# A change to a kernel

A Trainium2 kernel in Tile for eight cores. Each change is traced through the code before it is run; then its result is given, and at the end why.

## The inputs

From the reference program:

~~~python
kernel_name = 'mk_seq_preln_d1_jaxref_r8_77fbf1'
_drawn_inputs = setup_float32
def setup_float32(seed: int=0):
    np.random.seed(seed)
    _w = jnp.asarray
    def _L0_attn_setup():
        import jax, jax.numpy as jnp
        import numpy as np
        N_HEADS = 16
        key = jax.random.key(0)
        ks = jax.random.split(key, 9)
        B, S, D = (2, 256, 256)
        s = 0.02
        return {'X': jax.random.normal(ks[0], (B, S, D), jnp.float32), 'Wq': jax.random.normal(ks[1], (D, D), jnp.float32) * s, 'bq': jax.random.normal(ks[2], (D,), jnp.float32) * s, 'Wk': jax.random.normal(ks[3], (D, D), jnp.float32) * s, 'bk': jax.random.normal(ks[4], (D,), jnp.float32) * s, 'Wv': jax.random.normal(ks[5], (D, D), jnp.float32) * s, 'bv': jax.random.normal(ks[6], (D,), jnp.float32) * s, 'Wo': jax.random.normal(ks[7], (D, D), jnp.float32) * s, 'bo': jax.random.normal(ks[8], (D,), jnp.float32) * s}
    _L0_attn_in = _L0_attn_setup()
    def _L0_ffn_setup():
        import jax, jax.numpy as jnp
        import numpy as np
        K_TOP = 2
        key = jax.random.key(0)
        k0, k1, k2 = jax.random.split(key, 3)
        B, S, D, E, F = (4, 256, 256, 8, 256)
        x = jax.random.normal(k0, (B, S, D), dtype=jnp.float32)
        Wr = jax.random.normal(k1, (D, E), dtype=jnp.float32) * 0.02
        We = jax.random.normal(k2, (E, D, F), dtype=jnp.float32) * 0.02
        be = jnp.zeros((E, F), dtype=jnp.float32)
        return {'x': x, 'Wr': Wr, 'We': We, 'be': be}
    _L0_ffn_in = _L0_ffn_setup()
    _d = {'L0_attn_X': _L0_attn_in['X'], 'L0_attn_Wq': _L0_attn_in['Wq'], 'L0_attn_bq': _L0_attn_in['bq'], 'L0_attn_Wk': _L0_attn_in['Wk'], 'L0_attn_bk': _L0_attn_in['bk'], 'L0_attn_Wv': _L0_attn_in['Wv'], 'L0_attn_bv': _L0_attn_in['bv'], 'L0_attn_Wo': _L0_attn_in['Wo'], 'L0_attn_bo': _L0_attn_in['bo'], 'L0_ffn_Wr': _L0_ffn_in['Wr'], 'L0_ffn_We': _L0_ffn_in['We'], 'L0_ffn_be': _L0_ffn_in['be']}
    _x0 = _d['L0_attn_X']
    _d['L0_attn_X'] = jax.random.normal(jax.random.fold_in(jax.random.key(0), 1), (1, 2048, 256), dtype=_x0.dtype)
    del _x0
    return _d
def setup_float32(seed=0):
    import zlib
    import numpy as np
    out = dict(_drawn_inputs(seed))
    spreads = {'L0_ffn_be': (0.0, 0.1)}
    factors = {'L0_attn_Wq': 8.0,
     'L0_attn_bq': 8.0,
     'L0_attn_Wk': 8.0,
     'L0_attn_bk': 8.0,
     'L0_attn_Wv': 4.347,
     'L0_attn_bv': 2.722}
    for name, (base, spread) in spreads.items():
        noise = np.random.default_rng([zlib.crc32(name.encode()), seed]).standard_normal(out[name].shape)
        drawn = base * np.exp(spread * noise) if base else spread * noise
        out[name] = jnp.asarray(drawn.astype(out[name].dtype))
    for name, factor in factors.items():
        out[name] = (out[name] * factor).astype(out[name].dtype)
    return out
def setup_inputs():
    return {k: jnp.asarray(v).astype(jnp.bfloat16) for k, v in setup_float32(0).items()}
~~~

## The kernel

This version passes the check below.

~~~python
import math
from concourse import bass, mybir
from concourse.libnrt import CoreAddress, get_dma_mask_from_physical, logical_to_physical_core_id
F32 = mybir.dt.float32
BF16 = mybir.dt.bfloat16
F16 = mybir.dt.float16
I32 = mybir.dt.int32
ACT = mybir.ActivationFunctionType
ALU = mybir.AluOpType
S, D, H, DH, E = 2048, 256, 16, 16, 8
P = 128
EPS = 1e-5
NEG = -1.0e9
SHIFT = 45.0
DEN_LO, DEN_HI = 1.2e-32, 1.0e33
SAFE = P
def input_shard_spec():
    return {}
def kernel(tc, ins, outs):
    nc = tc.nc
    X = ins["L0_attn_X"][0]
    out = outs[0]
    Wq, Wk, Wv, Wo = (ins["L0_attn_W" + n][:] for n in "qkvo")
    bq, bv, bo = (ins["L0_attn_b" + n][:] for n in "qvo")
    Wr, We, be = (ins["L0_ffn_" + n][:] for n in ("Wr", "We", "be"))
    with (
        tc.sbuf_pool(name="const", bufs=1) as cp,
        tc.sbuf_pool(name="work", bufs=2) as wp,
        tc.psum_pool(name="sc", bufs=2) as scp,
        tc.psum_pool(name="oa", bufs=1) as oap,
        tc.psum_pool(name="wk", bufs=2) as wkp,
    ):
        with tc.manual_schedule():
            body(tc, nc, X, out, (Wq, Wk, Wv, Wo), (bq, bv, bo), (Wr, We, be), cp, wp, scp, oap, wkp)
def body(tc, nc, X, out, attn_w, attn_b, ffn, cp, wp, scp, oap, wkp):
    Wq, Wk, Wv, Wo = attn_w
    bq, bv, bo = attn_b
    Wr, We, be = ffn
    V, A, G, T, SP = nc.vector, nc.scalar, nc.gpsimd, nc.tensor, nc.sync
    A.preload_act_table_set("natural_log_exp_and_others")
    xq = [cp.tile([P, D], BF16, name=f"xq{t}") for t in range(2)]
    xk = [cp.tile([P, 4, D], BF16, name="xk0")]
    xs = {n: cp.tile([P, D], BF16, name="xs" + n) for n in ("near", "far")}
    w_sb = {n: cp.tile([P, 2, D], BF16, name=f"w{n}") for n in "qkvo"}
    bqc = cp.tile([P, 2], BF16, name="bqc")
    bvb = cp.tile([P, D], BF16, name="bvb")
    boT = cp.tile([P, 2], BF16, name="boT")
    bo_z = cp.tile([P, D], BF16, name="bo_z")
    wr_sb = cp.tile([P, 2, E], BF16, name="wr_sb")
    we_sb = cp.tile([P, 2, E, D], BF16, name="we_sb")
    be_sb = cp.tile([2 * E, D], BF16, name="be_sb")
    sel = cp.tile([2 * E, E, P], F16, name="sel")
    G.memset(be_sb[:], 0.0)
    Xk = X.rearrange("(q j p) d -> q p j d", q=4, p=P)
    Xq = X.rearrange("(t p c) d -> c t p d", t=2, c=8)
    def wsrc(w):
        return w.rearrange("(a p) d -> p a d", p=P)
    A.dma_start(out=w_sb["q"][:], in_=wsrc(Wq))
    A.dma_start(out=xk[0][:, 0, :], in_=Xk[0][:, 0, :])
    A.dma_start(out=w_sb["k"][:], in_=wsrc(Wk))
    pid = SP.partition_id()
    SP.dma_start(out=xq[0][:], in_=Xq[bass.ds(pid, 1)][0, 0])
    SP.dma_start(out=xk[0][:, 1:4, :], in_=Xk[0][:, 1:4, :])
    SP.dma_start(out=bqc[:], in_=bq.rearrange("(a p) -> p a", p=P))
    SP.dma_start(out=xs["near"][:], in_=X[bass.ds(pid * 64 + S // 4, P), :])
    SP.dma_start(out=w_sb["v"][:], in_=wsrc(Wv))
    SP.dma_start(out=xq[1][:], in_=Xq[bass.ds(pid, 1)][0, 1])
    SP.dma_start(out=bvb[:], in_=bv.partition_broadcast(P))
    SP.dma_start(out=xs["far"][:], in_=X[bass.ds(pid * P + S // 2, P), :])
    SP.dma_start(out=w_sb["o"][:], in_=wsrc(Wo))
    SP.dma_start(out=boT[:], in_=bo.rearrange("(a p) -> p a", p=P))
    SP.dma_start(out=wr_sb[:], in_=Wr.rearrange("(a p) e -> p a e", p=P))
    SP.dma_start(out=be_sb[0:E], in_=be)
    for a in range(2):
        SP.dma_start(out=we_sb[:, a], in_=We.rearrange("e (a p) f -> a p e f", p=P)[a])
    warm = cp.tile([P, 512], BF16, name="warm")
    G.memset(warm[:], 0.0)
    identf = cp.tile([P, P], F16, name="identf")
    identb = cp.tile([P, P], BF16, name="identb")
    for t in (identb, identf):
        G.memset(t[:], 0.0)
        G.affine_select(out=t[:], in_=t[:], compare_op=ALU.not_equal, fill=1.0, base=0,
                        pattern=[[-1, P]], channel_multiplier=1)
    epst = cp.tile([P, 1], F32, name="epst")
    mhalf = cp.tile([P, 1], F32, name="mhalf")
    half = cp.tile([P, 1], F32, name="half")
    for tile, value in ((epst, EPS), (mhalf, -0.5), (half, 0.5)):
        G.memset(tile[:], value)
    hsel = cp.tile([P, 4, 1], F32, name="hsel")
    G.memset(hsel[:], 1.0)
    for h in range(2):
        sl = slice(64 * h, 64 * h + 64)
        G.affine_select(out=hsel[sl], in_=hsel[sl], compare_op=ALU.is_ge, fill=0.0, base=0,
                        pattern=[[-16, 4], [0, 1]], channel_multiplier=1)
        G.affine_select(out=hsel[sl], in_=hsel[sl], compare_op=ALU.is_ge, fill=0.0, base=15,
                        pattern=[[16, 4], [0, 1]], channel_multiplier=-1)
    bqf = cp.tile([P, 2], F32, name="bqf")
    W0 = P + 8
    mt = cp.tile([P, W0], F32, name="mt")
    kind = cp.tile([P, P], BF16, name="kind")
    qind = cp.tile([P, 4, 16], BF16, name="qind")
    G.memset(mt[:], 0.0)
    G.memset(qind[:], 0.0)
    for h in range(2):
        sl = slice(64 * h, 64 * h + 64)
        G.affine_select(out=mt[sl], in_=mt[sl], compare_op=ALU.is_ge, fill=NEG, base=7,
                        pattern=[[-1, W0]], channel_multiplier=8)
        G.affine_select(out=qind[sl], in_=qind[sl], compare_op=ALU.not_equal, fill=1.0, base=0,
                        pattern=[[0, 4], [-1, 16]], channel_multiplier=1)
    gpid = G.partition_id()
    G.tensor_copy(out=kind[:], in_=mt[:, bass.ds(7 - gpid, P)])
    G.tensor_copy(out=bqf[:], in_=bqc[:])
    vp = [cp.tile([P, 4, H, 32], BF16, name="vp0")]
    kT_own = {n: cp.tile([P, 2, P], F16, name="kT_own_" + n) for n in xs}
    vp_own = {n: cp.tile([P, H, 32], BF16, name="vp_own_" + n) for n in xs}
    kT_all = {n: cp.tile([P, 8, 2 * P], F16, name="kT_all_" + n) for n in xs}
    vp_all = {n: cp.tile([P, 8, H * 32], BF16, name="vp_all_" + n) for n in xs}
    kT_of = {n: t[:].rearrange("p j (c k) -> p j c k", c=2) for n, t in kT_all.items()}
    vp_of = {n: t[:].rearrange("p j (h d) -> p j h d", d=32) for n, t in vp_all.items()}
    for views in (kT_of, vp_of):
        views["near"] = views["near"].rearrange("p (j two) a b -> p j two a b", two=2)[:, :, 0]
    mine = [cp.tile([P, D], BF16, name=f"mine{t}") for t in range(2)]
    every = [cp.tile([P, 7, D], BF16, name=f"every{t}") for t in range(2)]
    V.memset(vp[0][:, :, :, 16:32], 1.0)
    row0 = cp.tile([P, P], BF16, name="row0")
    ones = cp.tile([P, 1], F16, name="ones")
    G.memset(ones[:], 1.0)
    ok = [cp.tile([P, 4, 4, 1], F16, name=f"ok{t}") for t in range(2)]
    flag = [cp.tile([1, 1], I32, name=f"flag{t}") for t in range(2)]
    wT = {n: cp.tile([P, 2, D], BF16, name=f"wT{n}") for n in "qkvo"}
    def transpose_w(n, eng, early=False):
        if early:
            ps = scp.tile([P, 2, 2, D], BF16, name="sc")[:, 0]
        else:
            ps = wkp.tile([P, 2, D], BF16, name="wk")[:]
        for a in range(2):
            for b in range(2):
                T.transpose(ps[:, b, a * P:(a + 1) * P], w_sb[n][:, a, b * P:(b + 1) * P], identb[:])
        evac(eng, wT[n][:], ps)
    def evac(eng, dst, src):
        if eng is A:
            A.copy(out=dst, in_=src)
        else:
            V.tensor_copy(out=dst, in_=src)
    def stats(*pairs):
        sts = [wp.tile([P, 6], F32, name="st1", bufs=8) for _ in pairs]
        for st, (_, src) in zip(sts, pairs):
            V.bn_stats(out=st[:], in_=src)
        for st, (dst, _) in zip(sts, pairs):
            V.bn_aggr(out=dst, in_=st[:])
    class Norm:
        def __init__(self, n, name):
            self.mv = cp.tile([P, n, 2], F32, name="mv" + name)
            self.r = cp.tile([P, n], F32, name="r" + name)
            self.nm = cp.tile([P, n], F32, name="n" + name)
        def rstd_part(self, lo, hi):
            r = self.r[:, lo:hi]
            G.tensor_scalar(out=r, in0=self.mv[:, lo:hi, 1], scalar1=EPS, scalar2=None, op0=ALU.add)
            G.tensor_tensor(out=r, in0=r, in1=mhalf[:].to_broadcast([P, hi - lo]), op=ALU.pow)
        def nmr(self):
            G.tensor_tensor(out=self.nm[:], in0=self.mv[:, :, 0], in1=self.r[:], op=ALU.mult)
            G.tensor_scalar(out=self.nm[:], in0=self.nm[:], scalar1=-1.0, scalar2=None, op0=ALU.mult)
        def rstd(self, eng=G):
            if eng is G:
                self.rstd_part(0, self.mv.shape[1])
            else:
                A.activation(self.r[:], self.mv[:, :, 1], ACT.Ln, bias=epst[:, 0:1])
                A.activation(self.r[:], self.r[:], ACT.Exp, scale=-0.5)
        def apply(self, eng, i, dst, src):
            if eng is G:
                G.tensor_scalar(out=dst, in0=src, scalar1=self.r[:, i:i + 1], scalar2=self.nm[:, i:i + 1],
                                op0=ALU.mult, op1=ALU.add)
            else:
                eng.tensor_scalar(out=dst, in0=src, scalar1=self.mv[:, i, 0:1], scalar2=self.r[:, i:i + 1],
                                  op0=ALU.subtract, op1=ALU.mult)
    n_first = Norm(2, "f")
    n_k1 = Norm(1, "k01")
    n_k0 = Norm(2, "k0")
    n_q1 = Norm(1, "q1")
    n_own = {n: Norm(1, n) for n in xs}
    xqh = [cp.tile([P, D], F16, name=f"xqh{t}") for t in range(2)]
    xqT = [cp.tile([P, 2, P], F16, name=f"xqT{t}") for t in range(2)]
    qz = [[cp.tile([P, 4, P], F16, name=f"qz{t}{ch}") for ch in range(2)] for t in range(2)]
    def q_T(t):
        ps = wkp.tile([P, 2, P], F16, name="wk")
        for b in range(2):
            T.transpose(ps[:, b, :], xqh[t][:, b * P:(b + 1) * P], identf[:])
        V.tensor_copy(out=xqT[t][:], in_=ps[:])
    def q_proj(t):
        ps = wkp.tile([P, 2, 1, P], F32, name="wk")
        for ch in range(2):
            for b in range(2):
                T.matmul(ps[:, ch, 0, :], lhsT=wT["q"][:, b, ch * P:(ch + 1) * P], rhs=xqT[t][:, b, :],
                         start=(b == 0), stop=(b == 1))
        return ps
    def q_pad(t, ch, ps):
        V.scalar_tensor_tensor(
            out=qz[t][ch][:], in0=ps[:, ch].to_broadcast([P, 4, P]), scalar=bqf[:, ch:ch + 1],
            in1=hsel[:].to_broadcast([P, 4, P]), op0=ALU.add, op1=ALU.mult)
    xh = [[cp.tile([P, D], F16, name=f"xh{j}") for j in range(4 * q, 4 * q + 4)] for q in range(1)]
    xT = [cp.tile([P, 2, 4 * P], F16, name=f"xT{q}") for q in range(1)]
    kT = [cp.tile([P, 2, 4 * P], F16, name=f"kT{q}") for q in range(1)]
    def key_T(q, lo, hi, eng=V):
        n = hi - lo
        ps = wkp.tile([P, 2, n * P], F16, name="wk")
        for i in range(n):
            for b in range(2):
                T.transpose(ps[:, b, i * P:(i + 1) * P], xh[q][lo + i][:, b * P:(b + 1) * P], identf[:])
        evac(eng, xT[q][:, :, lo * P:hi * P], ps[:])
    def key_k(q, ch, lo=0, hi=4, eng=V):
        chs = [ch] if ch is not None else [0, 1]
        n = hi - lo
        ps = wkp.tile([P, len(chs), n * P], F32, name="wk")
        for i, c in enumerate(chs):
            for b in range(2):
                T.matmul(ps[:, i], lhsT=wT["k"][:, b, c * P:(c + 1) * P], rhs=xT[q][:, b, lo * P:hi * P],
                         start=(b == 0), stop=(b == 1))
        evac(eng, kT[q][:, chs[0]:chs[-1] + 1, lo * P:hi * P], ps[:])
    def key_v(q, lo, hi):
        n = hi - lo
        ps = wkp.tile([P, n, H, DH], F32, name="wk")
        for i in range(n):
            for b in range(2):
                T.matmul(ps[:, i], lhsT=xT[q][:, b, (lo + i) * P:(lo + i + 1) * P], rhs=wT["v"][:, b, :],
                         start=(b == 0), stop=(b == 1))
        V.tensor_tensor(
            out=vp[q][:, lo:hi, :, 0:16], in0=ps[:],
            in1=bvb[:].rearrange("p (o h d) -> p o h d", o=1, d=DH).to_broadcast([P, n, H, DH]), op=ALU.add)
    xh_own = {n: cp.tile([P, D], F16, name="xh_own_" + n) for n in xs}
    xT_own = {n: cp.tile([P, 2, P], F16, name="xT_own_" + n) for n in xs}
    def own_stats(n):
        stats((n_own[n].mv[:, 0, :], xs[n][:]))
        n_own[n].rstd()
        G.memset(vp_own[n][:, :, 16:32], 1.0)
    def own_norm(n):
        n_own[n].apply(V, 0, xh_own[n][:], xs[n][:])
    def own_T(n):
        ps = wkp.tile([P, 2, P], F16, name="wk")
        for b in range(2):
            T.transpose(ps[:, b, :], xh_own[n][:, b * P:(b + 1) * P], identf[:])
        V.tensor_copy(out=xT_own[n][:], in_=ps[:])
    def own_k(n):
        ps = wkp.tile([P, 2, P], F32, name="wk")
        for c in range(2):
            for b in range(2):
                T.matmul(ps[:, c], lhsT=wT["k"][:, b, c * P:(c + 1) * P], rhs=xT_own[n][:, b, :],
                         start=(b == 0), stop=(b == 1))
        V.tensor_copy(out=kT_own[n][:], in_=ps[:])
    def own_v(n):
        ps = wkp.tile([P, H, DH], F32, name="wk")
        for b in range(2):
            T.matmul(ps[:], lhsT=xT_own[n][:, b, :], rhs=wT["v"][:, b, :], start=(b == 0), stop=(b == 1))
        V.tensor_tensor(out=vp_own[n][:, :, 0:16], in0=ps[:], in1=bvb[:].rearrange("p (h d) -> p h d", d=DH),
                        op=ALU.add)
    spin_ps = []
    def spin(n, width=512):
        ps = spin_ps[-1]
        for _ in range(n * 512 // width):
            T.matmul(ps[:, 0:width], lhsT=warm[:, 0:P], rhs=warm[:, 0:width], start=True, stop=True,
                     skip_group_check=True)
    def keep_warm(n, tile):
        for _ in range(n):
            T.matmul(tile[:, 2:4], lhsT=warm[:, 0:P], rhs=warm[:, 0:256].rearrange("p (a b) -> p a b", a=2),
                     start=False, stop=True, skip_group_check=True)
    spin_ps.append(oap.tile([P, 4, P], F32, name="oacc1")[:].rearrange("p a b -> p (a b)"))
    spin(5, 64)
    stats((n_first.mv[:, 1, :], xk[0][:, 0, :]))
    transpose_w("q", A, True)
    stats((n_first.mv[:, 0, :], xq[0][:]))
    n_first.rstd(A)
    transpose_w("k", A, True)
    stats((n_k1.mv[:, 0, :], xk[0][:, 1, :]))
    n_k1.rstd()
    n_k1.nmr()
    n_k1.apply(G, 0, xh[0][1][:], xk[0][:, 1, :])
    spin(2, 128)
    n_first.apply(V, 0, xqh[0][:], xq[0][:])
    n_first.apply(V, 1, xh[0][0][:], xk[0][:, 0, :])
    stats((n_k0.mv[:, 0, :], xk[0][:, 2, :]))
    q_T(0)
    key_T(0, 0, 1, A)
    stats((n_k0.mv[:, 1, :], xk[0][:, 3, :]))
    n_k0.rstd()
    spin(2, 128)
    ps_q = q_proj(0)
    q_pad(0, 0, ps_q)
    key_k(0, None, 0, 1, A)
    q_pad(0, 1, ps_q)
    G.memset(bo_z[:], 0.0)
    G.memset(row0[:], 0.0)
    G.memset(row0[0:1, :], 1.0)
    SP.dma_start(out=bo_z[0:1, :], in_=bo.unsqueeze(0))
    spin(2, 128)
    cen = cp.tile([P, 2, D], BF16, name="cen")
    ov = out[0].rearrange("(t p c) d -> t p c d", t=2, c=8)
    opened = {}
    colls = {
        "keys": tc.collective(replica_groups=[list(range(8))], sems=2,
                              shared_outs=[d[n][:] for n in xs for d in (kT_all, vp_all)]),
        "rows": tc.collective(replica_groups=[list(range(8))], sems=2, shared_outs=[e[:] for e in every]),
    }
    def open_coll(name):
        opened[name] = colls[name].__enter__()
    def close_coll(name):
        colls[name].__exit__(None, None, None)
    def zero_slots(t):
        G.memset(every[t][:], 0.0)
    increments = {n: 0 for n in xs}
    def share_k(n):
        cc = opened["keys"]
        increments[n] += cc.remote_dma_broadcast_einops(
            kT_all[n][:], kT_own[n][:].rearrange("p c k -> p (c k)"), remote_sem=cc.sems[n == "far"],
            repeat="R p f -> S p R f")
    def share_v(n):
        cc = opened["keys"]
        increments[n] += cc.remote_dma_broadcast_einops(
            vp_all[n][:], vp_own[n][:].rearrange("p h d -> p (h d)"), remote_sem=cc.sems[n == "far"],
            repeat="R p f -> S p R f")
    def receive(n):
        cc = opened["keys"]
        cc.wait_inc(cc.sems[n == "far"], increments[n], acquire=[kT_all[n][:], vp_all[n][:]])
    def centering():
        G.memset(cen[:], -1.0 / D)
        for a in range(2):
            G.affine_select(out=cen[:, a], in_=cen[:, a], compare_op=ALU.not_equal, fill=1.0 - 1.0 / D, base=P * a,
                            pattern=[[-1, D]], channel_multiplier=1)
    def selectors():
        G.memset(sel[:], 0.0)
        G.affine_select(out=sel[:], in_=sel[:], compare_op=ALU.not_equal, fill=1.0, base=-E,
                        pattern=[[-1, E], [0, P]], channel_multiplier=1)
    def send(t):
        cc = opened["rows"]
        for arm in tc.SwitchCoreId([mybir.EngineType.Pool], n=128):
            rank = arm.logical % 8
            base = arm.logical - rank
            dst = logical_to_physical_core_id(base, arm.node_id_4)
            if rank:
                peer = CoreAddress.from_physical(dst)
                cc.remote_dma(
                    every[t][:, rank - 1, :], mine[t][:], remote_sem=cc.sems[t], pid=peer.pnc,
                    routing_id=peer.rid, dma_engine_mask=get_dma_mask_from_physical(arm.pa.phys, dst))
            else:
                cc.wait_entry_barrier(synchronizes=[every[t][:]])
                inc = 0
                for r in range(1, 8):
                    src = logical_to_physical_core_id(base + r, arm.node_id_4)
                    inc += get_dma_mask_from_physical(src, dst).bit_count()
                cc.wait_inc(cc.sems[t], inc, acquire=[every[t][:]])
    oacc = [oap.tile([P, 4, P], F32, name=f"oacc{t}") for t in range(2)]
    def head_of(g, m):
        return (g // 2) * 8 + 2 * m + (g % 2)
    def one(t, j):
        w = P - max(16 * j - P * t, 0)
        return [(t, j, w, (0, 1))] if w <= 64 else [(t, j, w, (0,)), (t, j, w, (1,))]
    def mix(*blocks):
        return [u for b in blocks for u in b]
    units = mix(*[one(0, j) for j in range(4)], *[one(1, j) for j in range(3)])
    units += mix(*[one(0, j) for j in range(4, 8)], one(1, 3), *[one(1, j) for j in (4, 5, 6, 7, 8, 9, 10, 11, 14, 15, 12, 13)])
    n_u = len(units)
    ptiles = {}
    def scores(u):
        t, j, w, chs = units[u]
        q, jj = divmod(j, 4)
        diag = j >= 8 * t
        ps = scp.tile([P, 2, 512], F32, name="sc")
        for ci, ch in enumerate(chs):
            for rt in range(2):
                rows = slice(64 * rt, 64 * rt + 64)
                o = ps[:, rt, ci * 4 * w:(ci + 1) * 4 * w].rearrange("p (a w) -> p a w", w=w)
                if j < 4:
                    keys = kT[0][rows, ch, jj * P:(jj + 1) * P]
                else:
                    keys = kT_of["near"][rows, j - 4, ch, :] if j < 8 else kT_of["far"][rows, j - 8, ch, :]
                T.matmul(o, lhsT=keys, rhs=qz[t][ch][rows, :, P - w:P],
                         start=(ci == 0), stop=not diag, skip_group_check=True)
                if diag:
                    T.matmul(o[:, :, 0:16], lhsT=kind[rows, :], rhs=qind[rows, :, :],
                             start=False, stop=True, skip_group_check=True)
        units_ps[u] = ps
        if u >= 2:
            exps(u)
    units_ps = {}
    def exps(u):
        t, j, w, chs = units[u]
        ps = units_ps.pop(u)
        n = len(chs)
        pt = wp.tile([P, 2, 4 * n * w], BF16, name="pt", bufs=12)
        A.activation(pt[:], ps[:, :, 0:4 * n * w], ACT.Exp, scale=0.25, bias=-SHIFT)
        ptiles[u] = pt
    started = set()
    def pv(u):
        t, j, w, chs = units[u]
        q, jj = divmod(j, 4)
        pt = ptiles.pop(u)
        if j < 4:
            vals = vp[0][:, j]
        else:
            vals = vp_of["near"][:, j - 4] if j < 8 else vp_of["far"][:, j - 8]
        for ci, ch in enumerate(chs):
            for gi in range(2):
                for m in range(4):
                    rt, a = m // 2, 2 * (m % 2) + gi
                    key = (t, m)
                    lo = ci * 4 * w + a * w
                    T.matmul(oacc[t][32 * m:32 * m + 32, 2 * ch + gi, P - w:P],
                             lhsT=vals[:, head_of(2 * ch + gi, m), :], rhs=pt[:, rt, lo:lo + w],
                             start=key not in started, stop=True, skip_group_check=True)
                    started.add(key)
    class Tail:
        def __init__(self, t, tag=""):
            self.t = t
            self.tag = tag
            mk = lambda shape, dt, name: cp.tile(shape, dt, name=f"{name}_{t}{tag}")
            self.tr = {}
            self.oT = mk([P, 2, P], BF16, "oT")
            self.x2 = mk([P, D], F32, "x2")
            self.mv = mk([P, 2], F32, "mv")
            self.rs = mk([P, 1], F32, "rs")
            self.sd = mk([P, 1], F32, "sd")
            self.ve = mk([P, 1], F32, "ve")
            self.x2T = mk([P, 2, P], F16, "x2T")
            self.mx = mk([P, 8], F32, "mx")
            self.sub = mk([P, E + 6], F32, "sub")
            self.top = mk([P, 8], F32, "top")
            self.rep = mk([P, E + 6], F32, "rep")
            G.memset(self.sub[:, E:E + 6], 1.0)
            G.memset(self.top[:, 2:8], 1.0)
            self.el = mk([P, E], F32, "el")
            self.num = mk([P, E], F32, "num")
            self.ng = 2 * E if not t and not tag else E
            self.numS = mk([P, self.ng], F16, "numS")
            self.den = mk([P, 1], F32, "den")
            self.rd = mk([P, 1], F32, "rd")
            self.gT = mk([self.ng, P], F16, "gT")
        def norm(self, b0, b1, tr=None):
            t, n = self.t, b1 - b0
            given = tr is not None
            if not given:
                tr = cp.tile([P, 4, n, 32], F32, name=f"tr{t}{b0}")
            rec = cp.tile([P, 4, n, 1], F32, name=f"rec{t}{b0}{self.tag}")
            on = cp.tile([P, 2, n, 2, 16], BF16, name=f"on{t}{b0}{self.tag}")
            if given:
                pass
            elif n == 4:
                V.transpose(out=tr[:].rearrange("p g b r -> p (g b r)"),
                            in_=oacc[t][:].rearrange("p g q -> p (g q)"))
            else:
                V.transpose(out=tr[:].rearrange("p g b r -> p g (b r)"), in_=oacc[t][:, :, 32 * b0:32 * b1])
            V.reciprocal(out=rec[:], in_=tr[:, :, :, 16:17])
            self.tr[b0] = tr
            for gp in range(2):
                V.tensor_tensor(
                    out=on[:, gp].rearrange("p b g d -> p g b d"), in0=tr[:, 2 * gp:2 * gp + 2, :, 0:16],
                    in1=rec[:, 2 * gp:2 * gp + 2].to_broadcast([P, 2, n, 16]), op=ALU.mult)
            if n == 4:
                V.transpose(out=self.oT[:].rearrange("p g q -> p (g q)"),
                            in_=on[:].rearrange("p h b g d -> p (h b g d)"))
            else:
                V.transpose(out=self.oT[:, :, 32 * b0:32 * b1], in_=on[:].rearrange("p h b g d -> p h (b g d)"))
        def check(self, b0, b1):
            den = self.tr[b0][:, :, :, 16:17]
            dst = ok[self.t][:, :, b0:b1]
            V.scalar_tensor_tensor(out=dst, in0=den, scalar=DEN_HI, in1=den, op0=ALU.min, op1=ALU.is_equal)
            V.scalar_tensor_tensor(out=dst, in0=den, scalar=DEN_LO, in1=dst, op0=ALU.is_ge, op1=ALU.mult)
        def pre_outT(self, pool, name):
            self.psT_t = pool.tile([P, 4, P], F32, name=name)
            self.psT = self.psT_t[:, 0:2]
            for b in range(2):
                sl = slice(b * P, (b + 1) * P)
                T.matmul(self.psT[:, b], lhsT=xqc[self.t][:, sl], rhs=identf[:], start=(b == 0), stop=False,
                         skip_group_check=True)
                for a in range(2):
                    T.matmul(self.psT[:, b], lhsT=cen[:, a, sl], rhs=boT[:, a:a + 1].to_broadcast([P, P]),
                             start=False, stop=False, skip_group_check=True)
        def projT(self):
            for b in range(2):
                for gp in range(2):
                    T.matmul(self.psT[:, b], lhsT=woc[:, gp, b * P:(b + 1) * P], rhs=self.oT[:, gp, :],
                             start=False, stop=(gp == 1), skip_group_check=True)
        def evacT(self, eng=V):
            evac(eng, self.x2T[:], self.psT)
        def pre_out(self, ps):
            self.psa = ps
            T.matmul(self.psa, lhsT=identb[:], rhs=xq[self.t][:], start=True, stop=False)
            T.matmul(self.psa, lhsT=row0[:], rhs=bo_z[:], start=False, stop=False)
        def proj(self):
            for gp in range(2):
                T.matmul(self.psa, lhsT=self.oT[:, gp, :], rhs=wT["o"][:, gp, :], start=False, stop=(gp == 1))
        def stat(self):
            stats((self.mv[:], self.psa))
        def keep(self, eng=V):
            evac(eng, self.x2[:], self.psa)
        def rstd(self, eng=G):
            if eng is A:
                A.activation(self.ve[:], self.mv[:, 1:2], ACT.Ln, bias=epst[:, 0:1])
                A.activation(self.rs[:], self.ve[:], ACT.Exp, scale=-0.5)
                A.activation(self.sd[:], self.ve[:], ACT.Exp, scale=0.5)
                return
            G.tensor_scalar(out=self.ve[:], in0=self.mv[:, 1:2], scalar1=EPS, scalar2=None, op0=ALU.add)
            for out, power in ((self.rs, mhalf), (self.sd, half)):
                G.tensor_tensor(out=out[:], in0=self.ve[:], in1=power[:], op=ALU.pow)
        def logits(self):
            ps = wkp.tile([P, 64], F32, name="wk")
            self.psl = ps[:, 0:E]
            self.psg = ps[0:1, 16:32]
            for b in range(2):
                T.matmul(self.psl, lhsT=self.x2T[:, b, :], rhs=wr_sb[:, b, :],
                         start=(b == 0), stop=(b == 1))
        def count(self):
            T.matmul(self.psg, lhsT=ones[:], rhs=ok[self.t][:].rearrange("p g b o -> p (g b o)"),
                     start=True, stop=True)
        def guard(self):
            V.tensor_reduce(out=flag[self.t][:], in_=self.psg, op=ALU.min, axis=mybir.AxisListType.X)
        def route_a(self):
            V.max(out=self.mx[:], in_=self.psl)
            V.tensor_scalar(out=self.sub[:, 0:E], in0=self.psl, scalar1=self.mx[:, 0:1], scalar2=None,
                            op0=ALU.subtract)
            V.tensor_scalar(out=self.top[:, 0:2], in0=self.mx[:, 0:2], scalar1=self.mx[:, 0:1], scalar2=None,
                            op0=ALU.subtract)
            V.match_replace(out=self.rep[:], in_to_replace=self.top[:], in_values=self.sub[:], imm_value=2.0)
        def route_b(self):
            A.activation(self.el[:], self.sub[:, 0:E], ACT.Exp, scale=self.rs[:, 0:1])
        def route_c(self):
            V.scalar_tensor_tensor(out=self.num[:], in0=self.rep[:, 0:E], scalar=2.0, in1=self.el[:],
                                   op0=ALU.is_equal, op1=ALU.mult)
            G.tensor_tensor(out=self.numS[:, 0:E], in0=self.num[:], in1=self.sd[:].to_broadcast([P, E]), op=ALU.mult)
            if self.ng > E:
                G.tensor_copy(out=self.numS[:, E:self.ng], in_=self.num[:])
        def route_d(self):
            V.tensor_reduce(out=self.den[:], in_=self.num[:], op=ALU.add, axis=mybir.AxisListType.X)
            V.reciprocal(out=self.rd[:], in_=self.den[:])
            V.tensor_tensor(out=self.rd[:], in0=self.rd[:], in1=self.rs[:], op=ALU.mult)
        def gate_T(self, eng=V, ps=None):
            if ps is None:
                ps = wkp.tile([self.ng, P], F16, name="wk")[:]
            T.transpose(ps, self.numS[:], identf[:])
            evac(eng, self.gT[:], ps)
        def expert_mm(self, ep, ps):
            for b in range(2):
                T.matmul(ps, lhsT=self.x2T[:, b, :],
                         rhs=we_sb[:, b, 2 * ep:2 * ep + 2, :].rearrange("p e f -> p (e f)"),
                         start=(b == 0), stop=(b == 1))
        def bias_mm(self, ps, start=True):
            T.matmul(ps, lhsT=self.gT[:], rhs=be_sb[0:self.ng], start=start, stop=True, skip_group_check=True)
    woc = cp.tile([P, 2, D], F16, name="woc")
    xqc = [cp.tile([P, D], F16, name=f"xqc{t}") for t in range(2)]
    nmean = [cp.tile([P, 1], F32, name=f"nmean{t}") for t in range(2)]
    def center_x(t):
        mean = (n_first if t == 0 else n_q1).mv[:, 0, 0:1]
        G.tensor_scalar(out=nmean[t][:], in0=mean, scalar1=-1.0, scalar2=None, op0=ALU.mult)
        G.tensor_scalar(out=xqc[t][:], in0=xq[t][:], scalar1=nmean[t][:, 0:1], scalar2=None, op0=ALU.add)
    def center_w():
        ps = wkp.tile([P, 2, D], F32, name="wk")
        for b in range(2):
            for a in range(2):
                T.matmul(ps[:, b], lhsT=w_sb["o"][:, a, b * P:(b + 1) * P], rhs=cen[:, a], start=(a == 0),
                         stop=(a == 1))
        V.tensor_copy(out=woc[:], in_=ps[:])
    tails = [Tail(0), Tail(1)]
    t0, t1 = tails
    def pre_outT_of(tl):
        tl.pre_outT(oap, "oacc0")
    def pre_out_of(tl):
        tl.pre_out(wkp.tile([P, D], F32, name="wk")[:])
    def projT_of(tl):
        tl.projT()
        tl.evacT()
    def proj_of(tl):
        if tl.tag:
            pre_out_of(tl)
        tl.proj()
        tl.stat()
        tl.keep()
    def logits_of(tl):
        tl.logits()
        if not tl.tag:
            tl.count()
        tl.route_a()
        if not tl.tag:
            tl.guard()
    def gates_of(tl):
        tl.route_b()
        tl.route_c()
        tl.route_d()
    def bias_of(tl):
        ps = wkp.tile([P, D], F32, name="wk")
        tl.bias_mm(ps[:])
        if tl.t and tl.tag:
            V.tensor_tensor(out=gsum[0], in0=ps[:], in1=tl.acc[:], op=ALU.add)
            V.tensor_copy(out=t1.rd[:], in_=tl.rd[:])
            V.tensor_copy(out=t1.x2[:], in_=tl.x2[:])
            return
        nxt = wp.tile([P, D], F32, name="acc")
        V.tensor_tensor(out=nxt[:], in0=ps[:], in1=tl.acc[:], op=ALU.add)
        V.scalar_tensor_tensor(out=mine[tl.t][:], in0=nxt[:], scalar=tl.rd[:, 0:1], in1=tl.x2[:],
                               op0=ALU.mult, op1=ALU.add)
    def expert_of(tl, ep):
        ps_t = oap.tile([P, 4, P], F32, name=f"oacc{1 - tl.t if tl.tag else 0}")
        ps = ps_t[:].rearrange("p a b -> p (a b)").rearrange("p (e f) -> p e f", f=D)
        tl.expert_mm(ep, ps.rearrange("p e f -> p (e f)"))
        for k in range(2):
            e = 2 * ep + k
            nxt = wp.tile([P, D], F32, name="acc")
            if e == 0:
                V.tensor_scalar(out=nxt[:], in0=ps[:, k, :], scalar1=tl.num[:, 0:1], scalar2=None, op0=ALU.mult)
            else:
                V.scalar_tensor_tensor(out=nxt[:], in0=ps[:, k, :], scalar=tl.num[:, e:e + 1], in1=tl.acc[:],
                                       op0=ALU.mult, op1=ALU.add)
            tl.acc = nxt
    gb = cp.tile([P, E, 1, P], F16, name="gb")
    xg = cp.tile([P, E, 2, P], F16, name="xg")
    t0_ps = []
    def gates_over_rows(lo):
        ps = wkp.tile([P, 4, 1, P], F32, name="wk")
        for e in range(lo, lo + 4):
            T.matmul(ps[:, e - lo, 0], lhsT=sel[:, e], rhs=t0.gT[:], start=True, stop=True)
        V.tensor_copy(out=gb[:, lo:lo + 4], in_=ps[:])
    def gate_inputs(lo):
        V.tensor_tensor(out=xg[:, lo:lo + 4], in0=t0.x2T[:].unsqueeze(1).to_broadcast([P, 4, 2, P]),
                        in1=gb[:, lo:lo + 4].to_broadcast([P, 4, 2, P]), op=ALU.mult)
    def gated_bias():
        tile = oap.tile([P, 4, P], F32, name="oacc0")
        t0_ps.extend((tile[:].rearrange("p a b -> p (a b)")[:, 0:D], tile))
        t0.bias_mm(t0_ps[0])
    def gated_experts(lo, hi):
        for e in range(lo, hi):
            for b in range(2):
                T.matmul(t0_ps[0], lhsT=xg[:, e, b, :], rhs=we_sb[:, b, e, :], start=False,
                         stop=(e == E - 1 and b == 1), skip_group_check=True)
    def gated_sum():
        V.scalar_tensor_tensor(out=mine[0][:], in0=t0_ps[0], scalar=t0.rd[:, 0:1], in1=t0.x2[:],
                               op0=ALU.mult, op1=ALU.add)
    def exact(t):
        with tc.sbuf_pool(name=f"exact{t}", bufs=1) as xp:
            exact_body(t, xp)
    def exact_body(t, xp):
        wide = (t + 1) * 1024
        mtx = xp.tile([P, wide + 8], F32, name=f"mtx{t}")
        mask = xp.tile([P, wide], F32, name=f"mask{t}")
        G.memset(mtx[:], 0.0)
        G.affine_select(out=mtx[:], in_=mtx[:], compare_op=ALU.is_ge, fill=NEG, base=7 + 1024 * t,
                        pattern=[[-1, wide + 8]], channel_multiplier=8)
        G.tensor_copy(out=mask[:], in_=mtx[:, bass.ds(7 - gpid, wide)])
        qa = xp.tile([P, 2, 4, P], F16, name=f"qa{t}")
        for ch in range(2):
            G.tensor_copy(out=qa[:, ch], in_=qz[t][ch][:])
        tr = cp.tile([P, 4, 4, 32], F32, name=f"trx{t}")
        scx = scp.tile([P, 2, 512], F32, name="sc")
        with tc.For_i(0, 2) as ch:
            with tc.For_i(0, 2) as gi:
                qs = xp.tile([P, 2, 1, P], F16, name=f"qs{t}")
                ks = xp.tile([P, 1, wide], F16, name=f"ks{t}")
                vs = xp.tile([P, wide // P, 1, 4, 1, 32], BF16, name=f"vs{t}")
                for i in range(2):
                    G.tensor_copy(out=qs[:, i], in_=qa[:, bass.ds(ch, 1), bass.ds(2 * i + gi, 1), :])
                for i in range(wide // 512):
                    if i == 0:
                        G.tensor_copy(out=ks[:, :, 0:512], in_=kT[0][:, bass.ds(ch, 1), :])
                        v_of = vp[0][:]
                    else:
                        n, lo = ("near", 0) if i == 1 else ("far", 4 * i - 8)
                        for j in range(4):
                            at_j = (4 * i + j) * P
                            G.tensor_copy(out=ks[:, :, at_j:at_j + P], in_=kT_of[n][:, lo + j, bass.ds(ch, 1), :])
                        v_of = vp_of[n][:, lo:lo + 4]
                    G.tensor_copy(
                        out=vs[:, 4 * i:4 * i + 4],
                        in_=v_of.rearrange("p j (h m l) d -> p j h m l d", h=2, m=4)[
                            :, :, bass.ds(ch, 1), :, bass.ds(gi, 1), :])
                acc = oap.tile([P, 4, P], F32, name=f"oacc{1 - t}")
                for m in range(4):
                    rt = m // 2
                    rows = slice(64 * rt, 64 * rt + 64)
                    sx = xp.tile([P, wide], F32, name=f"sx{t}")
                    for i in range(t + 1):
                        ps = scx
                        for k in range(2):
                            T.matmul(ps[:, k], lhsT=qs[rows, m % 2, 0, :],
                                     rhs=ks[rows, 0, 512 * (2 * i + k):512 * (2 * i + k + 1)], start=True, stop=True)
                        V.tensor_tensor(
                            out=sx[:, 1024 * i:1024 * i + 1024], in0=ps[:].rearrange("p a b -> p (a b)"),
                            in1=mask[:, 1024 * i:1024 * i + 1024], op=ALU.add)
                    top = xp.tile([P, 1], F32, name="topx")
                    V.tensor_reduce(out=top[:], in_=sx[:], op=ALU.max, axis=mybir.AxisListType.X)
                    V.tensor_scalar(out=top[:], in0=top[:], scalar1=-0.25, scalar2=None, op0=ALU.mult)
                    px = xp.tile([P, wide], BF16, name=f"px{t}")
                    A.activation(px[:], sx[:], ACT.Exp, scale=0.25, bias=top[:, 0:1])
                    for i in range(wide // 512):
                        ps = wkp.tile([P, 4, P], BF16, name="wk")
                        for k in range(4):
                            T.transpose(ps[:, k], px[:, 512 * i + P * k:512 * i + P * k + P], identb[:])
                        pT = xp.tile([P, 4, P], BF16, name="pTx")
                        V.tensor_copy(out=pT[:], in_=ps[:])
                        for k in range(4):
                            T.matmul(acc[32 * m:32 * m + 32, 0, :],
                                     lhsT=vs[:, 4 * i + k, 0, m, 0, :], rhs=pT[:, k],
                                     start=(i == 0 and k == 0), stop=True, skip_group_check=True)
                V.transpose(out=tr[:, bass.ds(2 * ch + gi, 1)].rearrange("p g b r -> p (g b r)"), in_=acc[:, 0, :])
        tl = Tail(t, "x")
        tl.norm(0, 4, tr)
        tl.pre_outT(oap, f"oacc{1 - t}")
        tl.projT()
        tl.evacT()
        proj_of(tl)
        tl.rstd()
        logits_of(tl)
        gates_of(tl)
        for ep in range(4):
            expert_of(tl, ep)
        tl.gate_T()
        bias_of(tl)
    five = (mybir.EngineType.SP, mybir.EngineType.PE, mybir.EngineType.DVE, mybir.EngineType.Activation, mybir.EngineType.Pool)
    safe_of = {}
    gsum = []
    def load_flag(t):
        safe_of[t] = nc.values_load(flag[t][:], engines=five, min_val=0, max_val=P)
    def fallback(t):
        safe = safe_of[t]
        with tc.If(safe >= SAFE, preferred_fallthrough_block=False) as is_safe:
            pass
        with is_safe.Else():
            exact(t)
    bg = {}
    def at(p, f, *a):
        bg.setdefault(p, []).append((f, a))
    def q1_proj():
        ps = q_proj(1)
        q_pad(1, 0, ps)
        q_pad(1, 1, ps)
    for p, (mid, end) in {
        1: ([(own_T, "near"), (q_T, 1)], [(own_k, "near"), (q1_proj,), (share_k, "near"), (centering,)]),
        2: ([(own_v, "near"), (share_v, "near"), (center_x, 0), (center_x, 1)], []),
        3: ([(key_v, 0, 0, 2)], [(key_v, 0, 2, 4), (own_stats, "far"), (selectors,)]),
        4: ([(own_norm, "far")], []),
        5: ([(own_T, "far")], [(receive, "near")]),
        6: ([(own_k, "far"), (share_k, "far")], []),
        7: ([(own_v, "far"), (share_v, "far"), (transpose_w, "o", V)], []),
        8: ([(center_w,)], [(t0.norm, 0, 4), (t0.check, 0, 4)]),
        9: ([(pre_outT_of, t0)], [(projT_of, t0)]),
        10: ([(logits_of, t0), (pre_out_of, t0), (proj_of, t0)], [(t0.rstd,), (receive, "far")]),
        11: ([], [(t0.route_b,), (t0.route_c,), (t0.route_d,)]),
        12: ([(t0.gate_T,)], [(close_coll, "keys")]),
        13: ([(gates_over_rows, 0), (gate_inputs, 0), (gates_over_rows, 4), (gate_inputs, 4)],
             [(zero_slots, 0), (zero_slots, 1), (open_coll, "rows")]),
        14: ([(gated_bias,), (gated_experts, 0, 1)], [(gated_experts, 1, 2)]),
        15: ([(gated_experts, 2, 4)], [(gated_experts, 4, 5)]),
        16: ([(gated_experts, 5, 7)], []),
        17: ([(gated_experts, 7, 8), (gated_sum,), (load_flag, 0)], [(t1.norm, 0, 2), (t1.check, 0, 2)]),
    }.items():
        for part, steps in enumerate((mid, end)):
            for f, *a in steps:
                at(2 * p + part, f, *a)
    scores(0)
    exps(0)
    key_T(0, 1, 2)
    spin(1, 128)
    scores(1)
    exps(1)
    for i in (2, 3):
        n_k0.apply(V, i - 2, xh[0][i][:], xk[0][:, i, :])
    key_k(0, None, 1, 2)
    open_coll("keys")
    stats((n_q1.mv[:, 0, :], xq[1][:]))
    n_q1.rstd()
    own_stats("near")
    scores(2)
    key_T(0, 2, 4)
    transpose_w("v", V)
    spin(1, 128)
    scores(3)
    key_k(0, 0, 2, 4)
    key_k(0, 1, 2, 4)
    own_norm("near")
    n_q1.apply(V, 0, xqh[1][:], xq[1][:])
    lagging = {1: (), 2: (), 3: (), 4: (0, 1, 2, 3), 5: (4, 5, 6, 7, 8), 6: (9, 10, 11, 12, 13)}
    warming = {7: 2, 8: 4, 9: 2, 11: 3, 12: 3, 13: 1}
    for p in range(1, n_u // 2):
        for u in (2 * p + 2, 2 * p + 3):
            if u < n_u:
                scores(u)
            if u % 2 == 0:
                for f, a in bg.pop(2 * p, []):
                    f(*a)
                if p in warming:
                    keep_warm(warming[p], wkp.tile([P, 4, P], F32, name="wk") if p < 9 else t0.psT_t)
        if p == n_u // 2 - 1:
            spin_ps.append(wkp.tile([P, 512], F32, name="wk")[:])
            spin(3)
        for u in lagging.get(p, (2 * p, 2 * p + 1)):
            pv(u)
            if u == n_u - 2:
                spin(2)
        for f, a in bg.pop(2 * p + 1, []):
            f(*a)
    t1.pre_outT(oap, "oacc0")
    t1.pre_out(scp.tile([P, 2, 512], F32, name="sc")[:, 0, 0:D])
    t1.norm(2, 4)
    fallback(0)
    send(0)
    SP.dma_start(out=ov[0][:, 0:1], in_=mine[0][:].rearrange("p (o d) -> p o d", o=1))
    SP.dma_start(out=ov[0][:, 1:8], in_=every[0][:])
    keep_warm(5, t1.psT_t)
    t1.proj()
    t1.projT()
    t1.stat()
    t1.evacT(A)
    t1.check(2, 4)
    t1.rstd(A)
    t1.logits()
    def bank(ps):
        return ps.rearrange("p (e f) -> p e f", f=D)
    pse = []
    for ep in range(4):
        if ep == 2:
            ps = oap.tile([P, 4, P], F32, name="oacc0")[:].rearrange("p a b -> p (a b)")
        elif ep == 1:
            ps = scp.tile([P, 2, 512], F32, name="sc")[:, 0]
        else:
            ps = wkp.tile([P, 512], F32, name="wk")[:]
        pse.append(bank(ps))
        if ep == 3:
            t1.route_b()
            t1.keep(A)
            t1.route_c()
            t1.guard()
        t1.expert_mm(ep, ps)
        if ep == 0:
            t1.route_a()
            t1.count()
    gsum.append(oap.tile([P, 4, P], F32, name="oacc1")[:].rearrange("p a b -> p (a b)")[:, 0:D])
    tmp = [cp.tile([P, D], BF16, name=f"tmp{e}") for e in range(E)]
    gT_ps = scp.tile([P, 2, 1024], F16, name="sc")[0:E, 0, 0:P]
    T.transpose(gT_ps, t1.numS[:], identf[:])
    for k in range(4):
        ea, ev = (0, 1, 4, 5)[k], (2, 3, 6, 7)[k]
        A.activation(tmp[ea][:], pse[ea // 2][:, ea % 2, :], ACT.Copy, scale=t1.num[:, ea:ea + 1])
        V.tensor_scalar(out=tmp[ev][:], in0=pse[ev // 2][:, ev % 2, :], scalar1=t1.num[:, ev:ev + 1], scalar2=None,
                        op0=ALU.mult)
        if k == 1:
            A.copy(out=t1.gT[:], in_=gT_ps)
        for e in (ea, ev):
            T.matmul(gsum[0], lhsT=identb[:], rhs=tmp[e][:], start=(k == 0 and e == ea), stop=(e == 7),
                     skip_group_check=True)
        if k == 2:
            t1.bias_mm(gsum[0], start=False)
    load_flag(1)
    t1.route_d()
    fallback(1)
    V.scalar_tensor_tensor(out=mine[1][:], in0=gsum[0], scalar=t1.rd[:, 0:1], in1=t1.x2[:],
                           op0=ALU.mult, op1=ALU.add)
    send(1)
    close_coll("rows")
    SP.dma_start(out=ov[1][:, 0:1], in_=mine[1][:].rearrange("p (o d) -> p o d", o=1))
    SP.dma_start(out=ov[1][:, 1:8], in_=every[1][:])
~~~

## The check

Each version is built for the chip and then run in the instruction-level simulator with its race detector on. The run must end, and the outputs must be finite and agree with the reference within bounds. A version can fail by a data race, a semaphore race, a deadlock, NaN or inf, wrong values, a read of memory that it has not written, or a refusal by the build. The simulator fills memory that was never written with NaN and refuses most reads of bytes that still belong to an earlier tile. Tile gives a tile its slot at its first write; tiles of one tag take their slots in the order in which the code first writes them, while other ready work may be reordered; a deadlock over slots is found when the kernel is built.

## Change 1, to the kernel above

~~~diff
--- before.py
+++ after.py
@@ -258,12 +258,12 @@
         for _ in range(n * 512 // width):
             T.matmul(ps[:, 0:width], lhsT=warm[:, 0:P], rhs=warm[:, 0:width], start=True, stop=True,
                      skip_group_check=True)
-    def keep_warm(n, tile):
+    def keep_warm(n, tile, start=False):
         for _ in range(n):
             T.matmul(tile[:, 2:4], lhsT=warm[:, 0:P], rhs=warm[:, 0:256].rearrange("p (a b) -> p a b", a=2),
-                     start=False, stop=True, skip_group_check=True)
+                     start=start, stop=True, skip_group_check=True)
     spin_ps.append(oap.tile([P, 4, P], F32, name="oacc1")[:].rearrange("p a b -> p (a b)"))
-    spin(5, 64)
+    spin(5, 32)
     stats((n_first.mv[:, 1, :], xk[0][:, 0, :]))
     transpose_w("q", A, True)
     stats((n_first.mv[:, 0, :], xq[0][:]))
@@ -273,7 +273,7 @@
     n_k1.rstd()
     n_k1.nmr()
     n_k1.apply(G, 0, xh[0][1][:], xk[0][:, 1, :])
-    spin(2, 128)
+    spin(2, 64)
     n_first.apply(V, 0, xqh[0][:], xq[0][:])
     n_first.apply(V, 1, xh[0][0][:], xk[0][:, 0, :])
     stats((n_k0.mv[:, 0, :], xk[0][:, 2, :]))
@@ -281,7 +281,7 @@
     key_T(0, 0, 1, A)
     stats((n_k0.mv[:, 1, :], xk[0][:, 3, :]))
     n_k0.rstd()
-    spin(2, 128)
+    spin(2, 64)
     ps_q = q_proj(0)
     q_pad(0, 0, ps_q)
     key_k(0, None, 0, 1, A)
@@ -290,7 +290,7 @@
     G.memset(row0[:], 0.0)
     G.memset(row0[0:1, :], 1.0)
     SP.dma_start(out=bo_z[0:1, :], in_=bo.unsqueeze(0))
-    spin(2, 128)
+    spin(2, 64)
     cen = cp.tile([P, 2, D], BF16, name="cen")
     ov = out[0].rearrange("(t p c) d -> t p c d", t=2, c=8)
     opened = {}
@@ -732,14 +732,14 @@
         2: ([(own_v, "near"), (share_v, "near"), (center_x, 0), (center_x, 1)], []),
         3: ([(key_v, 0, 0, 2)], [(key_v, 0, 2, 4), (own_stats, "far"), (selectors,)]),
         4: ([(own_norm, "far")], []),
-        5: ([(own_T, "far")], [(receive, "near")]),
+        5: ([(own_T, "far"), (transpose_w, "o", V)], [(receive, "near")]),
         6: ([(own_k, "far"), (share_k, "far")], []),
-        7: ([(own_v, "far"), (share_v, "far"), (transpose_w, "o", V)], []),
+        7: ([(own_v, "far"), (share_v, "far")], []),
         8: ([(center_w,)], [(t0.norm, 0, 4), (t0.check, 0, 4)]),
-        9: ([(pre_outT_of, t0)], [(projT_of, t0)]),
-        10: ([(logits_of, t0), (pre_out_of, t0), (proj_of, t0)], [(t0.rstd,), (receive, "far")]),
-        11: ([], [(t0.route_b,), (t0.route_c,), (t0.route_d,)]),
-        12: ([(t0.gate_T,)], [(close_coll, "keys")]),
+        9: ([(pre_out_of, t0)], []),
+        10: ([(pre_outT_of, t0)], [(receive, "far")]),
+        11: ([(projT_of, t0), (proj_of, t0), (t0.rstd,)], [(logits_of, t0)]),
+        12: ([(t0.route_b,), (t0.route_c,), (t0.route_d,)], [(t0.gate_T,), (close_coll, "keys")]),
         13: ([(gates_over_rows, 0), (gate_inputs, 0), (gates_over_rows, 4), (gate_inputs, 4)],
              [(zero_slots, 0), (zero_slots, 1), (open_coll, "rows")]),
         14: ([(gated_bias,), (gated_experts, 0, 1)], [(gated_experts, 1, 2)]),
@@ -773,7 +773,7 @@
     own_norm("near")
     n_q1.apply(V, 0, xqh[1][:], xq[1][:])
     lagging = {1: (), 2: (), 3: (), 4: (0, 1, 2, 3), 5: (4, 5, 6, 7, 8), 6: (9, 10, 11, 12, 13)}
-    warming = {7: 2, 8: 4, 9: 2, 11: 3, 12: 3, 13: 1}
+    warming = {7: 1, 9: 1, 12: 3}
     for p in range(1, n_u // 2):
         for u in (2 * p + 2, 2 * p + 3):
             if u < n_u:
@@ -782,7 +782,8 @@
                 for f, a in bg.pop(2 * p, []):
                     f(*a)
                 if p in warming:
-                    keep_warm(warming[p], wkp.tile([P, 4, P], F32, name="wk") if p < 9 else t0.psT_t)
+                    keep_warm(warming[p], wkp.tile([P, 4, P], F32, name="wk") if p < 10 else t0.psT_t,
+                              p < 10)
         if p == n_u // 2 - 1:
             spin_ps.append(wkp.tile([P, 512], F32, name="wk")[:])
             spin(3)
~~~

### Trace

1. The diff, hunk by hunk.
 - `keep_warm` takes `start=False` and passes it to its matmul; it touches columns `2:4` of the tile it is given.
 - `spin(5, 64)` becomes `spin(5, 32)`: `oacc1` bank, `warm`.
 - Three `spin(2, 128)` become `spin(2, 64)`: same bank.
 - `transpose_w("o", V)` moves from p=7 mid to p=5 mid: one `wk` tile, `wT["o"]`.
 - t0's tail is rearranged: p=9 mid `pre_out_of`; p=10 mid `pre_outT_of`; p=11 mid `projT_of`, `proj_of`, `rstd`, and end `logits_of`; p=12 mid `route_b/c/d`, and end `gate_T`, `close_coll`. Tags `wk` and `oacc0`.
 - `warming` becomes `{7: 1, 9: 1, 12: 3}`.
 - The `keep_warm` call picks a fresh `wk` tile for p<10, with `start=True` there.

2. The spins. `n * 512 // width` gives 80 matmuls of 32 columns for `spin(5, 32)`, and 16 of 64 columns for each `spin(2, 64)`. The operands `warm[:, 0:32]` and `ps[:, 0:32]` lie inside [P,512]. `warm` is written whole by `G.memset(warm[:], 0.0)`. The target is the early `oacc1` tile, which nobody reads, and each matmul has `start=True`. The count of PE work changes and nothing else does.

3. PSUM totals: `sc` is 2 x 2 banks, `oacc0` and `oacc1` one each, `wk` two, making 8. The diff adds no tag and no larger shape: the p=9 warm tile [P,4,P] F32 is 2048 bytes, one bank.

4. `transpose_w("o", V)` at p=5 mid follows `own_T` far. It reads `w_sb["o"]` (SP DMA, issued at the top) and `identb`, both tracked writes. Could V waiting on that DMA close a cycle? The SP queue ahead of it holds loads only; `bo_z`, which waits on a Pool memset, comes after it. `wk` sees `own_T`'s tile, evacuated by V, then this one, evacuated by V. Readers of `wT["o"]` are `proj` at p=11 and the later tails. `center_w` at p=8 reads `w_sb["o"]`, not the transpose. Closed.

5. Unit numbering, to place events. `one(0, 0..3)` have w 128, 112, 96, 80: units 0-7. `one(1, 0..2)` give 8-13. `one(0, 4..7)` have w 64 to 16: units 14-17. `one(1, 3)` gives 18, 19. Then j=4..11 give 20-35, and 14, 15, 12, 13 give 36-39. So n_u is 40 and p runs 1 to 19. The last t=0 units, 16 and 17, are consumed by `pv` at p=8, ahead of `t0.norm` at the end of p=8. Those places are unmoved.

6. Does `psa` held open from p=9 to p=11 starve `wk`? At p=9 mid `pre_out` writes a `wk` tile, slot a. `keep_warm(1, ...)` at p=9 writes a second tile, slot b. p=10 takes no `wk`: `pre_outT_of` uses `oacc0`, `receive` none, and p=10 is not in `warming`. At p=11 mid `projT_of` uses `psT`; then `proj`, `stat` and `keep` finish slot a. `logits` at p=11 end is the next `wk` tile, after both slots' last uses. If it takes slot a, it waits for `keep` on V, earlier in V's order. No cycle.

7. Is `psa`'s partial sum disturbed while open? Its first matmul has `start=True`, the second `start=False`, the closing two `start=False`. The Trainium skill's PSUM page states that a start matmul clears bits for the whole 2 KiB bank on the quadrants written. The p=9 `keep_warm` now has `start=True`, so its bank matters: it is a separate `wk` tile, hence slot b, another bank. At p=12 the target is `oacc0`. Nothing else starts in slot a's bank before `proj`.

8. `keep_warm` with `start=True` at p=7: a fresh `wk` tile after `own_v` far. The previous owner of that slot is evacuated by V, and Tile orders the write behind that read. The tile is never read. No open accumulation is in that bank.

9. `t0.psT_t` at p=12: it is created by `pre_outT` at p=10 mid, so the attribute exists. p=9 takes the `p < 10` arm, so it does not evaluate `t0.psT_t` before creation. At p=12 `start=False` writes columns 256-511, whose bits the b==0 start at p=10 cleared, so the first of three overwrites with zeros and the others add zero. `evacT` read only `psT`, columns 0-255, at p=11, with tracked ordering. Values are untouched.

10. `oacc0` order: `oacc[0]` is last read by V's transpose in `norm` at p=8 end; `pre_outT` at p=10 is next; then `gated_bias` at p=14 after the p=12 warm. Releases precede each first write. `check` reads `tr`, in SBUF.

11. Producer before reader in the tail. `oT` p=8 → `projT` p=11. `x2T` from `evacT` p=11 mid → `logits` p=11 end. `mv` from `stat` → `rstd` on Pool, p=11 mid. `sub` from `route_a` p=11 end and `rs` → `route_b` p=12 mid. `num`, `sd` → `route_c`. `den`, `rd` from `route_d`. `numS` → `gate_T` p=12 end → `gT` → `gates_over_rows` p=13 mid. `x2` from `keep` → `gated_sum` p=17. `flag[0]` from `guard` p=11 → `load_flag` p=17. Could `bg` reverse anything? `at(2 * p + part, ...)` keeps list order, and each key is popped once. Every read follows its write.

12. `logits` and `count` share a bank: `count`'s `start=True` clears bits, not data, and the logits group is already complete; V reads after. Same tile, so the two engines are serialised.

13. Pool order. `receive` far at p=10 end now precedes `rstd`. Could the far receive wait on something behind it, on this core or a peer? It waits for `share_k` and `share_v` of "far" at p=6 and p=7, which on every core precede p=10 and depend on `own_k`/`own_v` far. Those need no t0 tail result. The first score that reads far is unit 28, issued at p=13. `close_coll("keys")` still follows both receives, and `open_coll("rows")` still follows it at p=13. `increments` are counted at trace time before each `receive`. No semaphore count changes.

14. Fallback: `exact` uses `t` "x" tails, their own `pre_out_of` inside `proj_of` when `tl.tag` is set. For t0 `proj_of` skips it, so the p=9 call is the only one. No double start, no missing one.

15. Weighing. No fault was met. The riskiest new access is the `start=True` warm matmul at p=9 while `psa` is open; `wkp.tile([P, 4, P], F32, name="wk")` puts it in the other slot, and no further `wk` tile is requested before `keep`. The forecast is that the version builds, ends and agrees with the reference.

Verdict before the run: it passes the check (chance of passing: 92 in 100).

### Result

The version passed the check.

## Why change 1 passed

A near version read memory that it had not written, or went out of bounds:

~~~text
concourse.bass_interp.WorkerFailure: Worker process crashed during simulation: 1 (exit code 1), 2 (exit code 1), 3 (exit code 1), 4 (exit code 1), 5 (exit code 1), 6 (exit code 1), 7 (exit code 1), 8 (exit code 1)
Worker 1 raised RuntimeError: Attempt to read data for psum tensor wk_978 (id: 51) accessed memory that's potentially conflicting with
- wk_917 (line 553, id: 47)
(The other workers' errors are in this exception's `raised`, and on stderr.)
~~~

From that version to this one:

~~~diff
--- before.py
+++ after.py
@@ -259,8 +259,8 @@
             T.matmul(ps[:, 0:width], lhsT=warm[:, 0:P], rhs=warm[:, 0:width], start=True, stop=True,
                      skip_group_check=True)
-    def keep_warm(n, tile):
+    def keep_warm(n, tile, start=False):
         for _ in range(n):
             T.matmul(tile[:, 2:4], lhsT=warm[:, 0:P], rhs=warm[:, 0:256].rearrange("p (a b) -> p a b", a=2),
-                     start=False, stop=True, skip_group_check=True)
+                     start=start, stop=True, skip_group_check=True)
     spin_ps.append(oap.tile([P, 4, P], F32, name="oacc1")[:].rearrange("p a b -> p (a b)"))
     spin(5, 32)
@@ -783,5 +783,6 @@
                     f(*a)
                 if p in warming:
-                    keep_warm(warming[p], wkp.tile([P, 4, P], F32, name="wk") if p < 10 else t0.psT_t)
+                    keep_warm(warming[p], wkp.tile([P, 4, P], F32, name="wk") if p < 10 else t0.psT_t,
+                              p < 10)
         if p == n_u // 2 - 1:
             spin_ps.append(wkp.tile([P, 512], F32, name="wk")[:])
~~~

The risk is the warm-up matmul at p=9. It writes columns 256 to 511 of a fresh `wk` tile. Taking the two slots in turn, p=7 to p=9 run `own_v`, warm tile, `center_w`, `pre_out`, warm tile, so the p=9 warm tile inherits `center_w`'s bank. `center_w`'s second start, at b==1, cleared the bits of the whole bank, and its writes then left those of columns 256 to 511 set, which are exactly the columns the warm-up writes.

The Trainium skill's PSUM page gives the rule: without `first_mm`, a matmul adds where the bit is set, and so uses the old bytes. The near version had `start=False` here; its message names a read for `wk_978` of bytes conflicting with `wk_917`. The message does not name the functions, but line 553, counted back from the hunk header at line 732, is `center_w`'s `wkp.tile` line. Counting the PSUM tiles from 1 in the order in which the code makes them, `center_w`'s is the 47th and the p=9 warm tile the 51st, which agrees with the two ids.

The `p < 10` argument gives `start=True`, which clears the bank's bits and overwrites. The p=7 tile is less exposed: by turns its slot held `own_k`, 256 columns, and `start` cleared the rest.

The default must stay False for `psT_t`. At p=12 `pre_outT`'s b==0 start had already cleared columns 256 to 511. In `keep_warm(5, t1.psT_t)` the group is still open, and a start would clear bits before `projT` adds.

In the earlier passing kernel p=7 by turns followed `own_v`, 256 columns; what protected its p=8 warm tile is not settled by the printed lines.

On a chip. No chip run of this version is shown, and a pass in the simulator leaves that open.

The trace in hindsight. Step 7 came nearest, by putting the p=9 warm tile in another bank than `psa`, and step 9 correctly closed p=12. Yet steps 7 and 8 treat `start=True` only as a danger to others. No step asks whose bits the fresh tile inherits, which is what the new argument answers; step 15 therefore names the riskiest access but not its protection.

Step 13 is false where the far receive "waits for `share_k` and `share_v`": `wait_inc` executes nothing, and later users of `kT_all` and `vp_all` wait, first unit 28's scores at p=13.

The pass settles the doubts about slots in steps 4 and 6 for the build and simulator.

To carry over. When a warm-up matmul with `start=False` targets a fresh PSUM tile, or its place among tiles of that tag moves, check which columns the slot's previous owner left with bits set; when adding `start=True`, check that no group is open in that bank.
